# A change to a kernel

A Trainium2 kernel in Tile. Each change is traced through the code before it is run; then its result is given, and at the end why.

## The inputs

From the reference program:

~~~python
kernel_name = 'mk_sandwich_d1_jaxref_r4_b7be8c'
~~~

The reference program's inputs, by name, type and shape:

~~~text
L0_attn_x: float32 [2, 4096, 256]
L0_attn_W_in: float32 [1024, 256]
L0_attn_W_x: float32 [34, 512]
L0_attn_W_dt: float32 [512, 1]
L0_attn_b_dt: float32 [512]
L0_attn_A_log: float32 [512, 16]
L0_attn_B_bias: float32 [16]
L0_attn_C_bias: float32 [16]
L0_attn_B_norm_w: float32 [16]
L0_attn_C_norm_w: float32 [16]
L0_attn_rope_freqs: float32 [8]
L0_attn_D: float32 [512]
L0_attn_W_out: float32 [256, 512]
L0_ffn_ln1_g: float32 [256]
L0_ffn_ln1_b: float32 [256]
L0_ffn_w1: float32 [1024, 256]
L0_ffn_b1: float32 [1024]
L0_ffn_ln2_g: float32 [1024]
L0_ffn_ln2_b: float32 [1024]
L0_ffn_w2: float32 [256, 1024]
L0_ffn_b2: float32 [256]
~~~

## The kernel

This version passes the check below. Parts that the changes do not touch are left out, as marked.

~~~python
from contextlib import ExitStack
import concourse.bass as bass
import concourse.tile as tile
from concourse import mybir
from concourse.masks import make_identity
from concourse._compat import with_exitstack
F32 = mybir.dt.float32
AF = mybir.ActivationFunctionType
ALU = mybir.AluOpType
AX = mybir.AxisListType
PSUM = bass.MemoryType.PSUM
P = 128
G = 32
T = 512
NC4 = T // P
DM = 256
DI = 512
NJ = DI // P
NS = 16
NG = P // G
NQ = NS // NG
HID = 1024
NH = HID // P
LN_EPS = 1e-5
# ... lines 25 to 32 left out
def mamba_ffn_kernel(
    ctx: ExitStack,
    tc: tile.TileContext,
    x: bass.AP,
    w_inT: bass.AP,
    w_xT: bass.AP,
    w_dt: bass.AP,
    b_dt: bass.AP,
    a_log: bass.AP,
    b_bias: bass.AP,
    c_bias: bass.AP,
    b_norm: bass.AP,
    c_norm: bass.AP,
    rope_freqs: bass.AP,
    d_skip: bass.AP,
    w_outT: bass.AP,
    ln1_g: bass.AP,
    ln1_b: bass.AP,
    w1T: bass.AP,
    b1: bass.AP,
    ln2_g: bass.AP,
    ln2_b: bass.AP,
    w2T: bass.AP,
    b2: bass.AP,
    out: bass.AP,
):
    nc = tc.nc
    B, L, _ = x.shape
    NBLK = L // T
    NB = B * NBLK
    const = ctx.enter_context(tc.tile_pool(name="const", bufs=1))
    small = ctx.enter_context(tc.tile_pool(name="small", bufs=2))
    p1 = ctx.enter_context(tc.tile_pool(name="p1", bufs=1))
    scan = ctx.enter_context(tc.tile_pool(name="scan", bufs=2))
    ps_da = ctx.enter_context(tc.tile_pool(name="ps_da", bufs=4, space=PSUM))
    ps_y = ctx.enter_context(tc.tile_pool(name="ps_y", bufs=1, space=PSUM))
    ps_mm = ctx.enter_context(tc.tile_pool(name="ps_mm", bufs=2, space=PSUM))
    ps_ff = ctx.enter_context(tc.tile_pool(name="ps_ff", bufs=1, space=PSUM))
    ctx.enter_context(tc.manual_schedule())
    special = nc.scalar.activation
    def mm_tile(shape, name):
        return ps_mm.tile(shape, F32, tag="mm", name=name)
    def tokens(ap, k):
# ... lines 76 to 85 stand in the diff
    nc.vector.tensor_scalar_mul(nident, ident, -1.0)
    fold = const.tile([P, G], F32, name="fold")
    nc.vector.tensor_add(fold, ident[:, 0:G], ident[:, G : 2 * G])
    nc.vector.tensor_add(fold, fold, ident[:, 2 * G : 3 * G])
# ... lines 90 to 101 stand in the diff
    nc.scalar.dma_start(wx, w_xT.rearrange("(j p) s -> p j s", p=P))
    wo = const.tile([P, NJ, DM], F32, name="wo")
    nc.gpsimd.dma_start(wo, w_outT.rearrange("(j p) m -> p j m", p=P))
    def column(src, n, name):
# ... lines 106 to 114 stand in the diff
    g2 = column(ln2_g, NH, "g2")
    lb2 = column(ln2_b, NH, "lb2")
    b1c = column(b1, NH, "b1c")
    bcbias = const.tile([P, 2, NS], F32, name="bcbias")
    nc.gpsimd.dma_start(bcbias[:, 0, :], b_bias.partition_broadcast(P))
    nc.gpsimd.dma_start(bcbias[:, 1, :], c_bias.partition_broadcast(P))
    bcnorm = const.tile([P, 2, NS], F32, name="bcnorm")
    nc.gpsimd.dma_start(bcnorm[:, 0, :], b_norm.partition_broadcast(P))
    nc.gpsimd.dma_start(bcnorm[:, 1, :], c_norm.partition_broadcast(P))
    b2bc = const.tile([P, DM], F32, name="b2bc")
    nc.gpsimd.dma_start(b2bc, b2.partition_broadcast(P))
    aneg = const.tile([P, NJ, NQ, NG], F32, name="aneg")
    for n in range(NG):
        for j in range(NJ):
            nc.sync.dma_start(
                aneg[n * G : (n + 1) * G, j],
                bass.AP(
                    tensor=a_log.tensor,
                    offset=a_log.offset + j * P * NS + n,
                    ap=[[NS, G], [NG, NQ], [G * NS, NG], [1, 1]],
                ),
            )
    freqs = const.tile([P, NS // 2], F32, name="freqs")
    nc.gpsimd.dma_start(freqs, rope_freqs.partition_broadcast(P))
    def decay_rates():
        special(aneg, aneg, AF.Exp)
        nc.vector.tensor_scalar(aneg, aneg, -1.0, -A_FLOOR, ALU.mult, ALU.min)
    def centre_out():
        wom = small.tile([P, NJ], F32, tag="rows", name="wom")
        nc.vector.tensor_reduce(wom, wo, AX.X, ALU.add)
        nc.vector.tensor_scalar_mul(wom, wom, 1.0 / DM)
        for j in range(NJ):
            nc.vector.tensor_scalar_sub(wo[:, j, :], wo[:, j, :], wom[:, j : j + 1])
    w1q = const.tile([P, 2, HID], F32, name="w1q")
    w2q = const.tile([P, NH, DM + 1], F32, name="w2q")
    def ternary(src, wide, nk, width):
# ... lines 151 to 153 left out
        def load():
            nc.sync.dma_start(
                w.rearrange("p (k n) -> p k n", k=nk), src.rearrange("(k p) n -> p k n", p=P)
            )
        def magnitude():
            rows = small.tile([P, 1], F32, tag="rows", name="rows")
            nc.scalar.activation(q, w, AF.Abs, accum_out=rows)
            t["rows"] = rows
        def total():
            tot = mm_tile([P, 1], "tot")
            nc.tensor.matmul(tot, lhsT=ones, rhs=t["rows"], start=True, stop=True)
            t["tot"] = tot
        def scales():
            mean = small.tile([P, 1], F32, tag="mean", name="mean")
            nc.vector.tensor_scalar(mean, t["tot"], 1.0 / (DM * HID), 1e-5, ALU.mult, ALU.max)
            t["scale"] = small.tile([P, 1], F32, tag="scale", name="scale")
            nc.vector.reciprocal(t["scale"], mean)
            t["inv"] = small.tile([P, 1], F32, tag="inv", name="inv")
            nc.vector.reciprocal(t["inv"], t["scale"])
        def round_():
            nc.vector.tensor_scalar(q, w, t["scale"], ROUND, ALU.mult, ALU.add)
            nc.vector.tensor_scalar(q, q, ROUND, -1.0, ALU.subtract, ALU.max)
        def clip():
            nc.vector.tensor_scalar(q, q, 1.0, t["inv"], ALU.min, ALU.mult)
# ... lines 178 to 181 left out
        return w.rearrange("p (k n) -> p k n", k=nk), [
            load, magnitude, total, scales, round_, clip, apart, together,
        ]
    def weights_1(wide):
        w, steps = ternary(w1T, wide, 2, HID)
        t = {}
        def offsets():
            t["pb"] = mm_tile([P, NH], "pb1")
            for f in range(NH):
# ... lines 191 to 203 left out
    def weights_2(wide):
        w, steps = ternary(w2T, wide, NH, DM)
        t = {}
        def offsets():
            t["pb"] = mm_tile([P, DM], "pb2")
            for f in range(NH):
                nc.tensor.matmul(
                    t["pb"],
                    lhsT=lb2[:, f : f + 1].to_broadcast([P, P]),
                    rhs=w[:, f, :],
                    start=(f == 0),
                    stop=(f == NH - 1),
                )
        def gains():
            nc.vector.tensor_add(b2bc, t["pb"], b2bc)
            for f in range(NH):
                nc.vector.tensor_scalar_mul(w[:, f, :], w[:, f, :], g2[:, f : f + 1])
        def hidden_mean():
            t["pm"] = mm_tile([P, DM], "pm")
            for f in range(NH):
                nc.tensor.matmul(
                    t["pm"], lhsT=ones, rhs=w[:, f, :], start=(f == 0), stop=(f == NH - 1)
                )
        def centre():
            m = p1.tile([P, DM], F32, tag="junk", name="m2")
            nc.vector.tensor_scalar_mul(m, t["pm"], 1.0 / HID)
            nc.vector.tensor_sub(w, w, m[:, None, :].to_broadcast([P, NH, DM]))
        def output_mean():
            wm = small.tile([P, NH + 1], F32, tag="wm", name="wm", bufs=1)
            nc.vector.tensor_reduce(wm[:, 0:NH], w, AX.X, ALU.add)
            nc.vector.tensor_reduce(wm[:, NH : NH + 1], b2bc, AX.X, ALU.add)
            nc.vector.tensor_scalar_mul(wm, wm, 1.0 / DM)
            t["wm"] = wm
        def finish():
            wm = t["wm"]
            for f in range(NH):
                nc.vector.tensor_scalar_sub(w2q[:, f, 0:DM], w[:, f, :], wm[:, f : f + 1])
            nc.vector.tensor_scalar_sub(b2bc, b2bc, wm[:, NH : NH + 1])
# ... lines 242 to 248 stand in the diff
            self.src, self.scale, self.eps, self.name = src, scale, eps, name
            self.mv = small.tile([P, NC4, 2], F32, tag="mv", name=f"mv_{name}")
            self.st = small.tile([P, NC4, 6], F32, tag="st", name=f"st_{name}")
        def stats(self, cs):
            for c in cs:
# ... lines 254 to 266 stand in the diff
                nc.scalar.activation(
                    self.o[:, c, :],
                    self.src[:, c, :],
                    AF.Identity,
                    bias=self.nm[:, c : c + 1],
                    scale=self.rs[:, c : c + 1],
                )
        def turn(self, kk):
            if kk == 0:
                self.oT = p1.tile([P, 2, T], F32, tag="oT", name=f"oT_{self.name}")
                self.pt = {}
            self.pt[kk] = mm_tile([P, T], f"pt_{self.name}_{kk}")
            for c in range(NC4):
                nc.tensor.transpose(
                    self.pt[kk][:, c * P : (c + 1) * P],
                    self.o[:, c, kk * P : (kk + 1) * P],
                    ident,
                )
        def evict(self, kk):
            nc.scalar.copy(self.oT[:, kk, :], self.pt[kk])
    class Block:
        pass
    def new_block(k):
        s = Block()
# ... lines 291 to 299 stand in the diff
        for kk in range(2):
            nc.tensor.matmul(
                s.pz[e],
                lhsT=wi[:, kk, e * P : (e + 1) * P],
                rhs=s.na.oT[:, kk, :],
                start=(kk == 0),
                stop=(kk == 1),
            )
    def keep(s, e):
        if e == 0:
            s.xp = p1.tile([P, NJ, T], F32, tag="xp", name=f"xp_{s.k}")
            s.zs = {}
        if e >= NJ:
            s.zs[e - NJ] = p1.tile([P, T], F32, tag="zs", name=f"zs_{s.k}_{e - NJ}", bufs=8)
        nc.scalar.copy(s.xp[:, e, :] if e < NJ else s.zs[e - NJ], s.pz.pop(e))
    def silu_x(s):
        special(s.xp, s.xp, AF.Silu)
        s.xlast = small.tile([P, NJ], F32, tag="xlast", name=f"xlast_{s.k}")
        nc.scalar.copy(s.xlast, s.xp[:, :, T - 1])
    def silu_z(s, js):
        for j in js:
            special(s.zs[j], s.zs[j], AF.Silu)
    def bc_project(s, cs):
        if cs[0] == 0:
            s.pbc = ps_ff.tile([P, NC4, 2 * NS + 2], F32, tag="ff", name=f"pbc_{s.k}")
        for c in cs:
            for j in range(NJ):
                nc.tensor.matmul(
                    s.pbc[:, c, :],
                    lhsT=s.xp[:, j, c * P : (c + 1) * P],
                    rhs=wx[:, j, :],
                    start=(j == 0),
# ... lines 332 to 346 stand in the diff
        nc.vector.tensor_scalar_max(s.lam, s.pbc[:, :, 2 * NS + 1], -87.0)
        s.bc = small.tile([P, NC4, 2, NS], F32, tag="bc", name=f"bc_{k}")
        nc.vector.tensor_add(
            s.bc,
            s.pbc[:, :, 0 : 2 * NS].rearrange("p c (s n) -> p c s n", s=2),
            bcbias[:, None, :, :].to_broadcast([P, NC4, 2, NS]),
        )
    def bc_square(s):
        special(s.lam, s.lam, AF.Exp, scale=-1.0)
# ... lines 356 to 365 stand in the diff
    def bc_scale(s):
        flat = s.bc.rearrange("p c s n -> p (c s) n")
        nc.gpsimd.tensor_mul(flat, flat, s.ms[:, :, None].to_broadcast([P, NC4 * 2, NS]))
        nc.gpsimd.tensor_mul(s.bc, s.bc, bcnorm[:, None, :, :].to_broadcast([P, NC4, 2, NS]))
# ... lines 370 to 417 stand in the diff
        nc.vector.tensor_scalar_sub(tn, turns, ROUND)
        for part in (PI2_HI, PI2_MID, PI2_LO):
            nc.vector.scalar_tensor_tensor(ang, tn, -part, ang, ALU.mult, ALU.add)
        nc.vector.tensor_scalar(s.ang, ang, -3.1415925, 3.1415925, ALU.max, ALU.min)
    def sines(s):
        k = s.k
        s.sn = small.tile([P, NC4, H], F32, tag="sn", name=f"sn_{k}")
        s.cs = small.tile([P, NC4, H], F32, tag="cs", name=f"cs_{k}")
        special(s.sn, s.ang, AF.Sin)
        special(s.cs, s.ang, AF.Sin, scale=0.5)
    def rotate_a(s):
        k, sn, cs = s.k, s.sn, s.cs
        nc.gpsimd.tensor_mul(cs, cs, cs)
        nc.gpsimd.tensor_scalar(cs, cs, -2.0, 1.0, ALU.mult, ALU.add)
        pairs = s.bc.rearrange("p c s (h two) -> p c s h two", two=2)
        ve, vo = pairs[:, :, :, :, 0], pairs[:, :, :, :, 1]
        snb = sn[:, :, None, :].to_broadcast([P, NC4, 2, H])
        csb = cs[:, :, None, :].to_broadcast([P, NC4, 2, H])
        s.tt = [
            small.tile([P, NC4, 2, H], F32, tag=f"t{i}", name=f"t{i}_{k}", bufs=1)
            for i in range(4)
        ]
        nc.gpsimd.tensor_mul(s.tt[0], ve, csb)
        nc.gpsimd.tensor_mul(s.tt[1], vo, snb)
        nc.gpsimd.tensor_mul(s.tt[2], ve, snb)
# ... lines 443 to 450 stand in the diff
        nc.gpsimd.tensor_mul(s.bdotc, s.rot[:, :, 0:NS], s.rot[:, :, NS : 2 * NS])
# ... lines 452 to 499 stand in the diff
        for m in range(2):
            t = scan.tile([P, T], F32, tag="bc"[m], name=f"{'bc'[m]}_{s.k}_{q}", bufs=5)
            for n in range(NG):
                nc.sync.dma_start(
                    t[n * G : (n + 1) * G, :],
                    s.bc_d[m * NS + NG * q + n, :].partition_broadcast(G),
                )
            pair.append(t)
        s.bcq[q] = pair
    def load_last(s):
        s.blast = scan.tile([P, NQ], F32, tag="blast", name=f"blast_{s.k}")
        for n in range(NG):
            nc.sync.dma_start(
                s.blast[n * G : (n + 1) * G, :],
                bass.AP(
                    tensor=s.bc_d.tensor,
                    offset=s.bc_d.offset + n * T + T - 1,
                    ap=[[0, G], [NG * T, NQ], [1, 1]],
# ... lines 518 to 531 stand in the diff
        if s.first:
            s.ini[j] = None
            return
# ... lines 535 to 541 stand in the diff
        s.ini[j] = ini
    das, us, prs, late = {}, {}, {}, []
    def unit_da(s, j, q, c):
        da = ps_da.tile([P, T], F32, tag="da", name=f"da_{s.k}_{j}_{q}_{c}")
        special(da, s.ch[j, "dtr"][:, c, :], AF.Exp, scale=aneg[:, j, q, c : c + 1])
# ... lines 547 to 553 stand in the diff
        da, u = das.pop((s.k, j, q, c)), us.pop((s.k, j, q, c))
        ini = 0.0 if s.ini[j] is None else s.ini[j][:, q, c : c + 1]
        last = s.hl[:, j, q, c : c + 1]
        pr = scan.tile([P, T], F32, tag="pr", name=f"pr_{name}", bufs=6)
        prs[s.k, j, q, c] = pr
        if c < 2:
            nc.vector.tensor_tensor_scan(da, da, u, ini, ALU.mult, ALU.add)
            nc.vector.tensor_mul(pr, da, s.bcq[q][1])
            nc.vector.tensor_copy(last, da[:, T - 1 : T])
        else:
            g = scan.tile([P, T], F32, tag="g", name=f"g_{name}", bufs=3)
            nc.vector.tensor_tensor_scan(g, da, u, ini, ALU.mult, ALU.add)
            def product():
                nc.gpsimd.tensor_mul(pr, g, s.bcq[q][1])
                nc.scalar.copy(last, g[:, T - 1 : T])
            late.append(product)
    def sum_states(s, j, q):
        if q == 0:
            s.y = ps_y.tile([P, T], F32, tag="y", name=f"y_{s.k}_{j}")
            nc.tensor.matmul(s.y, lhsT=nident, rhs=s.dx[j], start=True, stop=False)
        for c in range(NG):
            nc.tensor.matmul(
                s.y[c * G : (c + 1) * G, :],
                lhsT=fold,
                rhs=prs.pop((s.k, j, q, c)),
                start=False,
                stop=(q == NQ - 1),
# ... lines 581 to 583 left out
    def out_project(s, h):
        s.p2[h] = mm_tile([P, 2, DM], f"po_{s.k}_{h}")
        for i in range(2):
            c = 2 * h + i
            for j in range(NJ):
                nc.tensor.matmul(
                    s.p2[h][:, i, :],
# ... lines 591 to 593 left out
                    stop=(j == NJ - 1),
                )
    def out_square(s, h):
        ss = small.tile([P, 2], F32, tag="ss", name=f"ss_{s.k}_{h}")
        for i in range(2):
            junk = p1.tile([P, DM], F32, tag="junk", name=f"junk_{s.k}_{h}_{i}")
            nc.scalar.activation(junk, s.p2[h][:, i, :], AF.Square, accum_out=ss[:, i : i + 1])
        s.ff["ss", h] = ss
    def out_power(s, h):
        s.ff["rs", h] = small.tile([P, 2], F32, tag="rso", name=f"rso_{s.k}_{h}")
        power(s.ff["rs", h], s.ff["ss", h], 1.0 / DM, LN_EPS)
    def residual(s, h):
        po, rs = s.p2.pop(h), s.ff["rs", h]
        for i in range(2):
            xc = s.x[:, 2 * h + i, :]
            nc.vector.scalar_tensor_tensor(xc, po[:, i, :], rs[:, i : i + 1], xc, ALU.mult, ALU.add)
    def ffn_1(s, f):
        s.ph[f] = mm_tile([P, T], f"ph_{s.k}_{f}")
        for kk in range(2):
            nc.tensor.matmul(
                s.ph[f],
                lhsT=w1q[:, kk, f * P : (f + 1) * P],
                rhs=s.nh.oT[:, kk, :],
# ... lines 617 to 619 left out
    def ffn_keep(s, f):
        if f == 0:
            s.h1 = p1.tile([P, NH, T], F32, tag="h1", name=f"h1_{s.k}")
        nc.scalar.activation(s.h1[:, f, :], s.ph.pop(f), AF.Identity, bias=b1c[:, f : f + 1])
    def gelu(s):
        for h in range(2):
            fs = slice(4 * h, 4 * h + 4)
            special(s.h1[:, fs, :], s.h1[:, fs, :], AF.Gelu)
    def ffn_2(s, c):
        po = ps_ff.tile([P, DM + 1 + P], F32, tag="ff", name=f"pf_{s.k}_{c}")
        for f in range(NH):
            gT = s.h1[:, f, c * P : (c + 1) * P]
            nc.tensor.matmul(
                po[:, 0 : DM + 1],
                lhsT=gT,
                rhs=w2q[:, f, :],
                start=(f == 0),
                stop=(f == NH - 1),
                skip_group_check=True,
            )
            nc.tensor.matmul(
                po[:, DM + 1 :],
                lhsT=gT,
                rhs=gT,
                start=False,
                stop=(f == NH - 1),
                skip_group_check=True,
            )
        s.ff["po"] = po
    def ffn_sums(s, c):
        k, po = s.k, s.ff["po"]
        junk = p1.tile([P, DM], F32, tag="junk", name=f"junk2_{k}_{c}")
        ss = small.tile([P, 2], F32, tag="ssf", name=f"ssf_{k}_{c}")
# ... lines 653 to 663 stand in the diff
        o = s.o2[:, c, :]
        nc.vector.scalar_tensor_tensor(
            o, s.ff["po"][:, 0:DM], s.ff["rs"], b2bc, ALU.mult, ALU.add
        )
    def ffn_square(s, c):
        s.ff["so"] = small.tile([P, 1], F32, tag="so", name=f"so_{s.k}_{c}")
        junk = p1.tile([P, DM], F32, tag="junk", name=f"junk_{s.k}_{c}")
        nc.scalar.activation(junk, s.o2[:, c, :], AF.Square, accum_out=s.ff["so"])
    def ffn_power(s, c):
        s.ff["rg"] = small.tile([P, 1], F32, tag="rsg", name=f"rsg_{s.k}_{c}")
        power(s.ff["rg"], s.ff["so"], 1.0 / DM, LN_EPS)
    def finish(s, c):
        nc.vector.scalar_tensor_tensor(
            s.x[:, c, :], s.o2[:, c, :], s.ff["rg"], s.x[:, c, :], ALU.mult, ALU.add
        )
        if c == NC4 - 1:
            nc.sync.dma_start(tokens(out, s.k), s.x)
    def plan_ahead(s, prev):
        t = []
        def at(u, f, *args):
            t.append((u, len(t), lambda: f(*args)))
        def begin():
            s.na = Norm(s.xpre, 1.0, LN_EPS, f"a{s.k}")
        at(0, begin)
# ... lines 688 to 694 stand in the diff
        at(8, lambda: s.na.turn(1))
        at(9, lambda: s.na.evict(0))
        at(10, lambda: s.na.evict(1))
        for e in range(2 * NJ):
            at(11 + e, project, s, e)
            at(12 + e, keep, s, e)
        at(17, silu_x, s)
        at(19, bc_project, s, (0, 1))
        at(20, bc_project, s, (2, 3))
# ... lines 704 to 740 stand in the diff
        return sorted(t, key=lambda p: p[:2])
    def plan_behind(s):
        t = []
        def at(u, f, *args):
            t.append((u, len(t), lambda: f(*args)))
        def begin():
            s.x = x_load(s.k, "xpost")
        def norm():
            s.nh = Norm(s.x, 1.0 + LN_EPS, LN_EPS * LN_EPS, f"h{s.k}")
        at(0, begin)
        for h in range(2):
            at(5 + 2 * h, out_project, s, h)
            at(8 + 2 * h, out_square, s, h)
            at(9 + 2 * h, out_power, s, h)
            at(11 + 2 * h, residual, s, h)
        at(12, norm)
# ... lines 757 to 763 stand in the diff
        at(21, lambda: s.nh.turn(1))
# ... lines 765 to 775 stand in the diff
            at(u + 6, ffn_square, s, c)
            at(u + 7, ffn_power, s, c)
            at(u + 9, finish, s, c)
        return sorted(t, key=lambda p: p[:2])
    def plan_weights():
        wide = p1.tile([P, NH, T], F32, tag="h1", name="wide")
        t = []
        for i, f in enumerate([centre_out] + weights_1(wide) + weights_2(wide)):
            t.append((1 + 2 * i, i, f))
        return t
    units = [(k, j, q, c) for k in range(NB) for j in range(NJ) for q in range(NQ) for c in range(NG)]
    NU = NJ * NQ * NG
    issued = {"da": 0, "u": 0}
    def ahead(m, what, make):
        while issued[what] < min(m, len(units)):
            k, j, q, c = units[issued[what]]
            make(blocks[k], j, q, c)
            issued[what] += 1
    def run(plans, unit):
        for plan in plans:
            while plan and plan[0][0] <= unit:
                plan.pop(0)[2]()
    blocks = {0: new_block(0)}
# ... lines 799 to 805 stand in the diff
        if k + 1 < NB:
            nxt = blocks[k + 1] = new_block(k + 1)
            nxt.xpre = xnext
            plans.append(plan_ahead(nxt, cur))
        plans.append(plan_behind(prev) if prev is not None else plan_weights())
        for m in range(NU):
            j, q, c = m // (NQ * NG), m // NG % NQ, m % NG
            if q == 0 and c == 0:
                if j == 0:
                    initial(cur, prev, 0)
                if j < NJ - 1:
                    load_ch(cur, j + 1, "dtr")
                    load_ch(cur, j + 1, "vr")
            if q == NQ - 1 and c == 0 and j < NJ - 1:
                initial(cur, prev, j + 1)
            base = k * NU + m
            ahead(base + 4, "da", unit_da)
            ahead(base + 5, "u", unit_u)
            for f in late:
                f()
            late.clear()
            unit_scan(cur, j, q, c)
            if c == 2 and base > NG:
                kk, jj, qq, _ = units[base - 2 - NG]
                sum_states(blocks[kk], jj, qq)
            if c == 0 and base > 2 * NG:
                kk, jj, qq, _ = units[base - 2 * NG]
# ... lines 833 to 840 stand in the diff
        f()
    sum_states(cur, NJ - 1, NQ - 1)
    gate(cur, NJ - 1)
    run([plan_behind(cur)], 2 * NU)
_INS = [
    ("L0_attn_x", False),
    ("L0_attn_W_in", True),
    ("L0_attn_W_x", True),
    ("L0_attn_W_dt", False),
    ("L0_attn_b_dt", False),
    ("L0_attn_A_log", False),
    ("L0_attn_B_bias", False),
    ("L0_attn_C_bias", False),
    ("L0_attn_B_norm_w", False),
    ("L0_attn_C_norm_w", False),
    ("L0_attn_rope_freqs", False),
    ("L0_attn_D", False),
    ("L0_attn_W_out", True),
    ("L0_ffn_ln1_g", False),
    ("L0_ffn_ln1_b", False),
    ("L0_ffn_w1", True),
    ("L0_ffn_b1", False),
    ("L0_ffn_ln2_g", False),
# ... lines 864 to 867 left out
def kernel(**inputs):
# ... lines 869 to 875 left out
    for name, turned in _INS:
        a = _np.asarray(inputs[name])
        a = _np.ascontiguousarray(a.T if turned else a)
        arrays[f"in_{name}_dram"] = a
        args.append(nc.dram_tensor(f"in_{name}_dram", a.shape, _mybir.dt.from_np(a.dtype), kind="ExternalInput").ap())
    shape = arrays["in_L0_attn_x_dram"].shape
    args.append(nc.dram_tensor("out_0_dram", shape, F32, kind="ExternalOutput").ap())
# ... lines 883 to 886 left out
~~~

## The check

Each version is built for the chip and then run in the instruction-level simulator with its race detector on. The run must end, and the outputs must be finite and agree with the reference within bounds. A version can fail by a data race, a semaphore race, a deadlock, NaN or inf, wrong values, a read of memory that it has not written, or a refusal by the build. The simulator fills memory that was never written with NaN and refuses most reads of bytes that still belong to an earlier tile. Tile gives a tile its slot at its first write; tiles of one tag take their slots in the order in which the code first writes them, while other ready work may be reordered; a deadlock over slots is found when the kernel is built.

## Change 1, to the kernel above

~~~diff
--- before.py
+++ after.py
@@ -76,10 +76,14 @@
         b, t0 = k // NBLK, (k % NBLK) * T
         return ap[b, t0 : t0 + T, :].rearrange("(c p) d -> p c d", p=P)
     def x_load(k, tag):
-        xt = p1.tile([P, NC4, DM], F32, tag=tag, name=f"{tag}_{k}")
+        if tag == "h1":
+            xt = p1.tile([P, NH, T], F32, tag="h1", name=f"xpre_{k}")
+            xt = xt[:, 0:2, :].rearrange("p a (b d) -> p (a b) d", d=DM)
+        else:
+            xt = p1.tile([P, NC4, DM], F32, tag=tag, name=f"{tag}_{k}")
         nc.sync.dma_start(xt, tokens(x, k))
         return xt
-    xpre0 = x_load(0, "xpre")
+    xpre0 = x_load(0, "h1")
     ident = const.tile([P, P], F32, name="ident")
     make_identity(nc, ident)
     nident = const.tile([P, P], F32, name="nident")
@@ -90,12 +94,40 @@
     nc.vector.tensor_add(fold, fold, ident[:, 3 * G : 4 * G])
     ones = const.tile([P, P], F32, name="ones")
     nc.gpsimd.memset(ones, 1.0)
-    meancol = const.tile([P, 1], F32, name="meancol")
-    nc.gpsimd.memset(meancol, 1.0 / DI)
     mhalf = const.tile([P, 8], F32, name="mhalf")
     nc.gpsimd.memset(mhalf, -0.5)
-    rtmp = const.tile([P, 2, T + 1], F32, name="rtmp")
-    nc.gpsimd.memset(rtmp, 0.0)
+    zcol = const.tile([P, 1], F32, name="zcol")
+    nc.gpsimd.memset(zcol, 0.0)
+    def ones_where(name, base):
+        t = const.tile([P, P], F32, name=name)
+        nc.gpsimd.memset(t, 0.0)
+        nc.gpsimd.affine_select(
+            out=t,
+            in_=t,
+            compare_op=ALU.not_equal,
+            fill=1.0,
+            base=base,
+            pattern=[[-1, P]],
+            channel_multiplier=1,
+        )
+        return t
+    shift = ones_where("shift", 1)
+    wrap = ones_where("wrap", 1 - P)
+    upto = const.tile([P, P], F32, name="upto")
+    nc.gpsimd.affine_select(
+        out=upto,
+        in_=ones,
+        compare_op=ALU.is_ge,
+        fill=0.0,
+        base=0,
+        pattern=[[1, P]],
+        channel_multiplier=-1,
+    )
+    dtrow = const.tile([2, T], F32, name="dtrow")
+    nc.gpsimd.memset(dtrow, 1.0)
+    wbdt = const.tile([2, DI], F32, name="wbdt")
+    nc.sync.dma_start(wbdt[0:1, :], w_dt.rearrange("d o -> o d"))
+    nc.sync.dma_start(wbdt[1:2, :], b_dt[None, :])
     wi = const.tile([P, 2, 2 * DI], F32, name="wi")
     nc.sync.dma_start(wi, w_inT.rearrange("(k p) e -> p k e", p=P))
     wx = const.tile([P, NJ, 2 * NS + 2], F32, name="wx")
@@ -106,9 +138,6 @@
         t = const.tile([P, n], F32, name=name)
         nc.scalar.dma_start(t, src.rearrange("(j p) -> p j", p=P))
         return t
-    wdt = const.tile([P, NJ], F32, name="wdt")
-    nc.scalar.dma_start(wdt, w_dt.rearrange("(j p) o -> p (j o)", p=P))
-    bdt = column(b_dt, NJ, "bdt")
     dsk = column(d_skip, NJ, "dsk")
     g1 = column(ln1_g, 2, "g1")
     lb1 = column(ln1_b, 2, "lb1")
@@ -242,7 +271,7 @@
             nc.vector.memset(w2q[:, :, DM : DM + 1], 1.0)
         return steps + [offsets, gains, hidden_mean, centre, output_mean, finish]
     def power(dst, src, scale, eps):
-        nc.vector.tensor_scalar(dst, src, scale, eps, ALU.mult, ALU.add)
+        nc.gpsimd.tensor_scalar(dst, src, scale, eps, ALU.mult, ALU.add)
         nc.gpsimd.tensor_tensor(dst, dst, mhalf[:, : dst.shape[1]], ALU.pow)
     class Norm:
         def __init__(self, src, scale, eps, name):
@@ -254,13 +283,11 @@
                 nc.vector.bn_stats(self.st[:, c, :], self.src[:, c, :])
                 nc.vector.bn_aggr(self.mv[:, c, :], self.st[:, c, :])
         def power(self):
+            self.nm = small.tile([P, NC4], F32, tag="nm", name=f"nm_{self.name}")
+            nc.gpsimd.tensor_scalar(self.nm, self.mv[:, :, 0], -1.0, None, ALU.mult)
             self.rs = small.tile([P, NC4], F32, tag="rs", name=f"rs_{self.name}")
             power(self.rs, self.mv[:, :, 1], self.scale, self.eps)
-        def shift(self):
-            self.nm = small.tile([P, NC4], F32, tag="nm", name=f"nm_{self.name}")
-            nc.vector.scalar_tensor_tensor(
-                self.nm, self.mv[:, :, 0], -1.0, self.rs, ALU.mult, ALU.mult
-            )
+            nc.gpsimd.tensor_mul(self.nm, self.nm, self.rs)
             self.o = p1.tile([P, NC4, DM], F32, tag="o", name=f"o_{self.name}")
         def apply(self, cs):
             for c in cs:
@@ -291,9 +318,10 @@
         s.k, s.first = k, k % NBLK == 0
         s.bc_d = tc.dram_tile([2 * NS, T], F32, name=f"bc_d_{k}")
         s.dt_d = tc.dram_tile([DI, T], F32, name=f"dt_d_{k}")
-        s.v_d = tc.dram_tile([DI, T + 1], F32, name=f"v_d_{k}")
-        s.pz, s.dt, s.dx, s.vs, s.ph, s.bcq, s.ch, s.ini = {}, {}, {}, {}, {}, {}, {}, {}
-        s.p2, s.ff = {}, {}
+        s.v_d = tc.dram_tile([DI, T], F32, name=f"v_d_{k}")
+        s.c4_d = tc.dram_tile([DI], F32, name=f"c4_d_{k}")
+        s.pz, s.dtT, s.dx, s.vs, s.ph, s.bcq, s.ch, s.ini = {}, {}, {}, {}, {}, {}, {}, {}
+        s.p2, s.ff, s.pq, s.ps = {}, {}, {}, {}
         return s
     def project(s, e):
         s.pz[e] = mm_tile([P, T], f"pz_{s.k}_{e}")
@@ -332,15 +360,23 @@
                     stop=(j == NJ - 1),
                 )
     def dt_project(s):
-        s.pdt = ps_ff.tile([P, T], F32, tag="ff", name=f"pdt_{s.k}")
+        s.pdt = ps_ff.tile([1, T], F32, tag="ff", name=f"pdt_{s.k}")
         for j in range(NJ):
             nc.tensor.matmul(
                 s.pdt,
-                lhsT=wx[:, j, 2 * NS : 2 * NS + 1].to_broadcast([P, P]),
+                lhsT=wx[:, j, 2 * NS : 2 * NS + 1],
                 rhs=s.xp[:, j, :],
                 start=(j == 0),
                 stop=(j == NJ - 1),
             )
+    def dt_row(s):
+        nc.scalar.copy(dtrow[0:1, :], s.pdt)
+    def dt_spread(s, c):
+        pool, tag = ((ps_ff, "ff"), (ps_mm, "mm"), (ps_mm, "mm"), (ps_ff, "ff"))[c]
+        s.pq[c] = pool.tile([P, DI], F32, tag=tag, name=f"pq_{s.k}_{c}")
+        nc.tensor.matmul(
+            s.pq[c], lhsT=dtrow[:, c * P : (c + 1) * P], rhs=wbdt, start=True, stop=True
+        )
     def bc_take(s):
         k = s.k
         s.lam = small.tile([P, NC4], F32, tag="lam", name=f"lam_{k}")
@@ -356,10 +392,12 @@
         s.sq = small.tile([P, NC4, 2, NS], F32, tag="sq", name=f"sq_{s.k}", bufs=1)
         nc.gpsimd.tensor_mul(s.sq, s.bc, s.bc)
     def bc_power(s):
-        nc.vector.tensor_scalar_add(s.lam, s.lam, 1.0)
+        nc.gpsimd.tensor_scalar(s.lam, s.lam, 1.0, None, ALU.add)
         nc.vector.reciprocal(s.lam, s.lam)
         if s.first:
             nc.vector.memset(s.lam[0:1, 0:1], 1.0)
+        s.rem = small.tile([P, NC4], F32, tag="rem", name=f"rem_{s.k}")
+        nc.gpsimd.tensor_scalar(s.rem, s.lam, -1.0, 1.0, ALU.mult, ALU.add)
         s.ms = small.tile([P, NC4 * 2], F32, tag="ms", name=f"ms_{s.k}")
         nc.vector.tensor_reduce(s.ms, s.sq.rearrange("p c s n -> p (c s) n"), AX.X, ALU.add)
         power(s.ms, s.ms, 1.0 / NS, RMS_EPS)
@@ -370,48 +408,50 @@
     def softplus(s):
         if s.k == 0:
             special(freqs, freqs, AF.Softplus)
-        for j in range(NJ):
-            dt = p1.tile([P, T], F32, tag="dt", name=f"dt_{s.k}_{j}", bufs=4)
-            special(dt, s.pdt, AF.Softplus, bias=bdt[:, j : j + 1], scale=wdt[:, j : j + 1])
-            nc.sync.dma_start(s.dt_d[j * P : (j + 1) * P, :], dt)
-            s.dt[j] = dt
-    def dt_mean(s):
-        s.pmean = ps_ff.tile([1, T], F32, tag="ff", name=f"pmean_{s.k}")
-        for j in range(NJ):
+            nc.vector.tensor_scalar_mul(freqs, freqs, 1.0 / DI)
+        s.msum = small.tile([P, NC4], F32, tag="msum", name=f"msum_{s.k}")
+        for c in range(NC4):
+            if c == 3:
+                dt_spread(s, c)
+            dt = p1.tile([P, DI], F32, tag="dtT", name=f"dtT_{s.k}_{c}", bufs=4)
+            special(dt, s.pq.pop(c), AF.Softplus, accum_out=s.msum[:, c : c + 1])
+            s.dtT[c] = dt
+    def dt_sum(s, prev):
+        s.pa = ps_ff.tile([P, 4, NC4, H], F32, tag="ff", name=f"pa_{s.k}")
+        acc = s.pa[:, 3, 0, 0:NC4]
+        def add(c0, lhsT, rhs, start=False, stop=False):
             nc.tensor.matmul(
-                s.pmean, lhsT=meancol, rhs=s.dt[j], start=(j == 0), stop=(j == NJ - 1)
-            )
-    def dt_sum(s, prev):
-        s.cum = small.tile([1, T], F32, tag="cum", name=f"cum_{s.k}", bufs=1)
-        nc.vector.tensor_tensor_scan(
-            s.cum,
-            ones[0:1, 0:1].to_broadcast([1, T]),
-            s.pmean,
-            0.0 if s.first else prev.total,
-            ALU.mult,
-            ALU.add,
-        )
-        s.total = small.tile([1, 1], F32, tag="total", name=f"total_{s.k}")
-        nc.vector.tensor_copy(s.total, s.cum[:, T - 1 : T])
+                acc[:, c0:], lhsT=lhsT, rhs=rhs, start=start, stop=stop, skip_group_check=True
+            )
+        add(0, upto, s.msum, start=True)
+        for c in range(NC4 - 1):
+            n = NC4 - 1 - c
+            add(c + 1, ones, s.msum[:, c : c + 1].to_broadcast([P, n]), stop=s.first and n == 1)
+        if not s.first:
+            last = ident[:, P - 1 : P].to_broadcast([P, P])
+            add(0, last, prev.cum[:, NC4 - 1 : NC4].to_broadcast([P, NC4]), stop=True)
+    def dt_turn(s, j):
+        s.pz["dt"] = mm_tile([P, T], f"pdtj_{s.k}_{j}")
+        for c in range(NC4):
+            nc.tensor.transpose(
+                s.pz["dt"][:, c * P : (c + 1) * P], s.dtT[c][:, j * P : (j + 1) * P], ident
+            )
+    def dt_keep(s, j):
+        dt = p1.tile([P, T], F32, tag="dt", name=f"dt_{s.k}_{j}", bufs=2)
+        nc.scalar.copy(dt, s.pz.pop("dt"))
+        nc.sync.dma_start(s.dt_d[j * P : (j + 1) * P, :], dt)
     H = NS // 2
-    def dt_turn(s):
-        s.pa = ps_ff.tile([P, 3, NC4, H], F32, tag="ff", name=f"pa_{s.k}")
-        for c in range(NC4):
-            nc.tensor.matmul(
-                s.pa[:, 2, c, 0:1],
-                lhsT=s.cum[0:1, c * P : (c + 1) * P],
-                rhs=ones[0:1, 0:1],
-                start=True,
-                stop=True,
-            )
     def angles(s):
         k, pa = s.k, s.pa
         ang, turns = pa[:, 0], pa[:, 1]
         tn = small.tile([P, NC4, H], F32, tag="turns", name=f"tn_{k}", bufs=1)
         s.ang = small.tile([P, NC4, H], F32, tag="ang", name=f"ang_{k}")
+        acc = pa[:, 3, 0, 0:NC4]
+        s.cum = small.tile([P, NC4], F32, tag="cum", name=f"cum_{k}")
+        nc.vector.tensor_copy(s.cum, acc)
         nc.vector.tensor_mul(
             ang,
-            pa[:, 2, :, 0:1].to_broadcast([P, NC4, H]),
+            acc[:, :, None].to_broadcast([P, NC4, H]),
             freqs[:, None, :].to_broadcast([P, NC4, H]),
         )
         nc.vector.tensor_scalar(turns, ang, INV_2PI, ROUND, ALU.mult, ALU.add)
@@ -443,8 +483,8 @@
         nc.gpsimd.tensor_mul(s.tt[3], vo, csb)
     def rotate_b(s):
         k, tt = s.k, s.tt
-        s.rot = small.tile([P, NC4, 2 * NS + 1], F32, tag="rot", name=f"rot_{k}")
-        rp = s.rot[:, :, 0 : 2 * NS].rearrange("p c (s h two) -> p c s h two", s=2, two=2)
+        s.rot = small.tile([P, NC4, 2 * NS], F32, tag="rot", name=f"rot_{k}")
+        rp = s.rot.rearrange("p c (s h two) -> p c s h two", s=2, two=2)
         nc.gpsimd.tensor_sub(rp[:, :, :, :, 0], tt[0], tt[1])
         nc.gpsimd.tensor_add(rp[:, :, :, :, 1], tt[2], tt[3])
         s.bdotc = small.tile([P, NC4, NS], F32, tag="bdotc", name=f"bdotc_{k}", bufs=1)
@@ -452,48 +492,91 @@
     def bc_turn(s):
         s.prot = mm_tile([2 * NS, T], f"prot_{s.k}")
         for c in range(NC4):
-            nc.tensor.transpose(s.prot[:, c * P : (c + 1) * P], s.rot[:, c, 0 : 2 * NS], ident)
+            nc.tensor.transpose(s.prot[:, c * P : (c + 1) * P], s.rot[:, c, :], ident)
     def bc_store(s):
-        nc.vector.tensor_reduce(s.rot[:, :, 2 * NS], s.bdotc, AX.X, ALU.add)
         bct = p1.tile([2 * NS, T], F32, tag="bct", name=f"bct_{s.k}")
         nc.scalar.copy(bct, s.prot)
         nc.sync.dma_start(s.bc_d, bct)
-    def spread_row(s, col, name):
-        row = mm_tile([P, T], name)
+    def dot_sum(s):
+        s.dot = small.tile([P, NC4], F32, tag="dot", name=f"dot_{s.k}")
+        nc.vector.tensor_reduce(s.dot, s.bdotc, AX.X, ALU.add)
+    def dot_shift(s):
+        s.pdot = mm_tile([P, NC4], f"pdot_{s.k}")
+        nc.tensor.matmul(s.pdot, lhsT=shift, rhs=s.dot, start=True, stop=False, skip_group_check=True)
+        nc.tensor.matmul(
+            s.pdot[:, 1:NC4],
+            lhsT=wrap,
+            rhs=s.dot[:, 0 : NC4 - 1],
+            start=False,
+            stop=True,
+            skip_group_check=True,
+        )
+    def dot_take(s):
+        s.remdot = small.tile([P, NC4], F32, tag="remdot", name=f"remdot_{s.k}")
+        nc.vector.tensor_mul(s.remdot, s.pdot, s.rem)
+    def diagonal(s, col, name):
+        t = p1.tile([P, NC4, P], F32, tag="dg", name=f"{name}_{s.k}", bufs=2)
+        nc.gpsimd.tensor_mul(
+            t,
+            ident[:, None, :].to_broadcast([P, NC4, P]),
+            col[:, :, None].to_broadcast([P, NC4, P]),
+        )
+        return t
+    def diag_lam(s):
+        s.dlam = diagonal(s, s.lam, "dlam")
+    def diag_rem(s):
+        s.drem = diagonal(s, s.rem, "drem")
+    def diag_dot(s):
+        s.ddot = diagonal(s, s.remdot, "ddot")
+    def turned(s, ps, j, diag, back, start):
         for c in range(NC4):
+            lo = max(0, c * P - back)
+            skip = lo - (c * P - back)
             nc.tensor.matmul(
-                row[:, c * P : (c + 1) * P],
-                lhsT=col(c).to_broadcast([P, P]),
-                rhs=ident,
+                ps[:, lo : c * P - back + P],
+                lhsT=s.dtT[c][:, j * P : (j + 1) * P],
+                rhs=diag[:, c, skip:],
+                start=start and c == 0,
+                stop=(c == NC4 - 1),
+                skip_group_check=True,
+            )
+    def weigh(s, j):
+        s.ps[j] = mm_tile([P, T], f"ps_{s.k}_{j}")
+        turned(s, s.ps[j], j, s.dlam, 0, True)
+        turned(s, s.ps[j], j, s.drem, 1, False)
+    def weigh_x(s, j):
+        v = p1.tile([P, T], F32, tag="v", name=f"v_{s.k}_{j}", bufs=2)
+        nc.vector.tensor_mul(v, s.ps.pop(j), s.xp[:, j, :])
+        nc.sync.dma_start(s.v_d[j * P : (j + 1) * P, :], v)
+    def over(s):
+        s.po4 = mm_tile([P, NJ], f"po4_{s.k}")
+        for j in range(NJ):
+            nc.tensor.matmul(
+                s.po4[:, j : j + 1],
+                lhsT=s.dtT[0][:, j * P : (j + 1) * P],
+                rhs=s.drem[:, 0, 0:1],
                 start=True,
                 stop=True,
             )
-        return row
-    def lam_row(s, h):
-        s.plam = spread_row(s, lambda c: s.lam[:, c : c + 1], f"plam_{s.k}_{h}")
-        s.scr = mm_tile([P, T], f"scr_{s.k}_{h}")
-    def dot_row(s, h):
-        s.pdot = spread_row(s, lambda c: s.rot[:, c, 2 * NS : 2 * NS + 1], f"pdot_{s.k}_{h}")
-    def weigh(s, j):
-        r = rtmp[:, j % 2, :]
-        nc.vector.tensor_mul(s.scr, s.plam, s.dt[j])
-        nc.vector.tensor_sub(r[:, 0:T], s.dt[j], s.scr)
-        v = p1.tile([P, T + 1], F32, tag="v", name=f"v_{s.k}_{j}", bufs=2)
-        nc.vector.tensor_add(v[:, 0:T], s.scr, r[:, 1 : T + 1])
-        s.vs[j] = v
-    def weigh_x(s, prev, j):
-        v = s.vs[j]
-        nc.gpsimd.tensor_mul(v[:, 0:T], v[:, 0:T], s.xp[:, j, :])
-        if s.first:
-            nc.gpsimd.memset(v[:, T : T + 1], 0.0)
-        else:
-            nc.gpsimd.tensor_mul(v[:, T : T + 1], rtmp[:, j % 2, 0:1], prev.xlast[:, j : j + 1])
-        nc.sync.dma_start(s.v_d[j * P : (j + 1) * P, :], v)
+    def over_x(s, prev):
+        c4 = small.tile([P, NJ], F32, tag="c4", name=f"c4_{s.k}")
+        nc.vector.tensor_mul(c4, s.po4, prev.xlast)
+        nc.sync.dma_start(s.c4_d.rearrange("(j p) -> p j", p=P), c4)
     def skip(s, j):
-        nc.vector.tensor_mul(s.scr, s.pdot, rtmp[:, j % 2, 1 : T + 1])
-        s.dx[j] = p1.tile([P, T], F32, tag="dx", name=f"dx_{s.k}_{j}", bufs=5)
+        s.ps[j] = mm_tile([P, T], f"pw_{s.k}_{j}")
+        turned(s, s.ps[j], j, s.ddot, 1, True)
+        nc.tensor.matmul(
+            s.ps[j][:, T - 1 : T],
+            lhsT=ident,
+            rhs=zcol,
+            start=False,
+            stop=True,
+            skip_group_check=True,
+        )
+    def skip_x(s, j):
+        s.dx[j] = p1.tile([P, T], F32, tag="dx", name=f"dx_{s.k}_{j}", bufs=4)
         nc.vector.scalar_tensor_tensor(
-            s.dx[j], s.scr, dsk[:, j : j + 1], s.xp[:, j, :], ALU.subtract, ALU.mult
+            s.dx[j], s.ps.pop(j), dsk[:, j : j + 1], s.xp[:, j, :], ALU.subtract, ALU.mult
         )
     def load_bc(s, q):
         pair = []
@@ -518,14 +601,25 @@
                 ),
             )
     def load_ch(s, j, what):
-        width, src = (T, s.dt_d) if what == "dtr" else (T + 1, s.v_d)
-        t = scan.tile([P, NG, width], F32, tag=what, name=f"{what}_{s.k}_{j}")
+        src = s.dt_d if what == "dtr" else s.v_d
+        t = scan.tile([P, NG, T], F32, tag=what, name=f"{what}_{s.k}_{j}")
         for n in range(NG):
             nc.sync.dma_start(
                 t[n * G : (n + 1) * G],
                 src[j * P : (j + 1) * P, :].rearrange("(c i) t -> i c t", i=G),
             )
         s.ch[j, what] = t
+    def load_over(s):
+        s.over = scan.tile([P, NJ, NG], F32, tag="over", name=f"over_{s.k}")
+        for n in range(NG):
+            nc.sync.dma_start(
+                s.over[n * G : (n + 1) * G],
+                bass.AP(
+                    tensor=s.c4_d.tensor,
+                    offset=s.c4_d.offset,
+                    ap=[[1, G], [P, NJ], [G, NG], [1, 1]],
+                ),
+            )
     def initial(s, prev, j):
         if j == 0:
             s.hl = scan.tile([P, NJ, NQ, NG], F32, tag="hl", name=f"hl_{s.k}")
@@ -535,7 +629,7 @@
         ini = scan.tile([P, NQ, NG], F32, tag="ini", name=f"ini_{s.k}_{j}")
         nc.gpsimd.tensor_mul(
             ini,
-            s.ch[j, "vr"][:, :, T][:, None, :].to_broadcast([P, NQ, NG]),
+            s.over[:, j][:, None, :].to_broadcast([P, NQ, NG]),
             prev.blast[:, :, None].to_broadcast([P, NQ, NG]),
         )
         nc.gpsimd.tensor_add(ini, ini, prev.hl[:, j])
@@ -547,7 +641,7 @@
         das[s.k, j, q, c] = da
     def unit_u(s, j, q, c):
         u = scan.tile([P, T], F32, tag="u", name=f"u_{s.k}_{j}_{q}_{c}", bufs=5)
-        nc.gpsimd.tensor_mul(u, s.ch[j, "vr"][:, c, 0:T], s.bcq[q][0])
+        nc.gpsimd.tensor_mul(u, s.ch[j, "vr"][:, c, :], s.bcq[q][0])
         us[s.k, j, q, c] = u
     def unit_scan(s, j, q, c):
         name = f"{s.k}_{j}_{q}_{c}"
@@ -653,11 +747,12 @@
         nc.vector.scalar_tensor_tensor(
             junk[:, 0:P], po[:, DM + 1 :], 1.0 / HID, ident, ALU.mult, ALU.mult, accum_out=ss[:, 0:1]
         )
-        m = small.tile([P, 1], F32, tag="mf", name=f"mf_{k}_{c}")
-        nc.vector.tensor_scalar_mul(m, po[:, DM : DM + 1], 1.0 / HID)
-        nc.vector.scalar_tensor_tensor(ss[:, 1:2], m, m, ss[:, 0:1], ALU.mult, ALU.subtract)
+        m = small.tile([P, 2], F32, tag="mf", name=f"mf_{k}_{c}")
+        nc.vector.tensor_scalar_mul(m[:, 0:1], po[:, DM : DM + 1], 1.0 / HID)
+        nc.gpsimd.tensor_mul(m[:, 1:2], m[:, 0:1], m[:, 0:1])
+        nc.gpsimd.tensor_sub(ss[:, 1:2], ss[:, 0:1], m[:, 1:2])
         s.ff["rs"] = small.tile([P, 1], F32, tag="rsf", name=f"rsf_{k}_{c}")
-        power(s.ff["rs"], ss[:, 1:2], -1.0, LN_EPS)
+        power(s.ff["rs"], ss[:, 1:2], 1.0, LN_EPS)
     def ffn_out(s, c):
         if c == 0:
             s.o2 = p1.tile([P, NC4, DM], F32, tag="o", name=f"o2_{s.k}")
@@ -688,7 +783,6 @@
         at(0, lambda: s.na.stats((0, 1)))
         at(1, lambda: s.na.stats((2, 3)))
         at(2, lambda: s.na.power())
-        at(4, lambda: s.na.shift())
         at(5, lambda: s.na.apply((0, 1)))
         at(6, lambda: s.na.apply((2, 3)))
         at(8, lambda: s.na.turn(0))
@@ -704,37 +798,42 @@
         at(22, bc_take, s)
         at(22, dt_project, s)
         at(23, bc_square, s)
-        at(25, bc_power, s)
+        at(24, bc_power, s)
+        at(24, dt_row, s)
+        at(25, dt_spread, s, 0)
+        at(25, dt_spread, s, 1)
+        at(26, dt_spread, s, 2)
         at(26, softplus, s)
         at(28, bc_scale, s)
-        at(30, dt_mean, s)
-        at(32, dt_sum, s, prev)
-        at(33, dt_turn, s)
-        at(34, angles, s)
-        at(40, sines, s)
-        at(40, silu_z, s, range(NJ))
-        at(41, rotate_a, s)
-        at(42, rotate_b, s)
-        at(44, bc_turn, s)
-        at(45, bc_store, s)
-        at(45, lam_row, s, 0)
-        at(46, weigh, s, 0)
-        at(47, weigh_x, s, prev, 0)
-        at(48, weigh, s, 1)
-        at(49, weigh_x, s, prev, 1)
-        at(49, dot_row, s, 0)
-        at(50, skip, s, 0)
-        at(51, skip, s, 1)
-        at(52, lam_row, s, 1)
-        at(53, weigh, s, 2)
-        at(54, weigh_x, s, prev, 2)
-        at(55, weigh, s, 3)
-        at(56, weigh_x, s, prev, 3)
-        at(56, dot_row, s, 1)
-        at(57, skip, s, 2)
-        at(59, skip, s, 3)
+        at(28, dt_sum, s, prev)
+        for j in range(NJ):
+            at(29 + j, dt_turn, s, j)
+            at(30 + j, dt_keep, s, j)
+        at(30, angles, s)
+        at(30, diag_lam, s)
+        at(32, diag_rem, s)
+        at(34, sines, s)
+        at(34, silu_z, s, range(NJ))
+        at(35, rotate_a, s)
+        at(36, rotate_b, s)
+        at(38, bc_turn, s)
+        at(38, dot_sum, s)
+        at(39, bc_store, s)
+        at(39, dot_shift, s)
+        at(40, dot_take, s)
+        for j in range(NJ):
+            at(40 + 2 * j, weigh, s, j)
+            at(42 + 2 * j, weigh_x, s, j)
+        if not s.first:
+            at(48, over, s)
+            at(49, over_x, s, prev)
+            at(52, load_over, s)
+        at(48, diag_dot, s)
+        for j in range(NJ):
+            at(50 + 2 * j, skip, s, j)
+            at(52 + 2 * j, skip_x, s, j)
         at(48, load_ch, s, 0, "dtr")
-        at(50, load_ch, s, 0, "vr")
+        at(49, load_ch, s, 0, "vr")
         for q in range(NQ):
             at(49 + 4 * q, load_bc, s, q)
         at(60, load_last, s)
@@ -757,7 +856,6 @@
         at(12, lambda: s.nh.stats((0, 1)))
         at(14, lambda: s.nh.stats((2, 3)))
         at(15, lambda: s.nh.power())
-        at(17, lambda: s.nh.shift())
         at(18, lambda: s.nh.apply((0, 1)))
         at(19, lambda: s.nh.apply((2, 3)))
         at(21, lambda: s.nh.turn(0))
@@ -765,11 +863,11 @@
         at(22, lambda: s.nh.evict(0))
         at(23, lambda: s.nh.evict(1))
         for f in range(NH):
-            at(24 + f, ffn_1, s, f)
-            at(25 + f, ffn_keep, s, f)
-        at(34, gelu, s)
+            at(27 + f, ffn_1, s, f)
+            at(28 + f, ffn_keep, s, f)
+        at(38, gelu, s)
         for c in range(NC4):
-            u = 37 + 5 * c
+            u = 40 + 5 * c
             at(u, ffn_2, s, c)
             at(u + 3, ffn_sums, s, c)
             at(u + 5, ffn_out, s, c)
@@ -799,7 +897,7 @@
     blocks[0].xpre = xpre0
     run([plan_ahead(blocks[0], None)], NU)
     decay_rates()
-    xnext = x_load(1, "xpre")
+    xnext = x_load(1, "h1")
     for k in range(NB):
         cur, prev = blocks[k], blocks.get(k - 1)
         plans = []
@@ -833,8 +931,8 @@
                 if qq == NQ - 1:
                     gate(blocks[kk], jj)
             run(plans, m)
-            if m == 10 and k + 2 < NB:
-                xnext = x_load(k + 2, "xpre")
+            if m == 59 and k + 2 < NB:
+                xnext = x_load(k + 2, "h1")
         run(plans, 2 * NU)
         blocks.pop(k - 2, None)
     for f in late:
~~~

### Trace

1. The diff in order.
 - `x_load`: with tag "h1" it takes a [P, NH, T] tile under p1 tag "h1" (bufs=1) and views a third of it; `xpre` loses its own slot.
 - Constants: `meancol`, `rtmp`, `wdt`, `bdt` go; `zcol`, `shift`, `wrap`, `upto`, `dtrow`, `wbdt` come.
 - `power`, `Norm.power`: arithmetic moves to gpsimd; `shift()` is folded in.
 - `new_block`: `v_d` narrows, `c4_d` is new.
 - `dt_project`, `dt_row`, `dt_spread`, `softplus`, `dt_sum`, `dt_turn`, `dt_keep`, `angles`: dt is made transposed, in tags "ff" and "mm".
 - `dot_*`, `diag_*`, `turned`, `weigh`, `over`, `skip`: the weighting goes through PE.
 - `load_ch`, `load_over`, `initial`, `unit_u`, `ffn_sums`: new widths and operands.
 - Plans: new unit numbers; later x loads become `x_load(k + 2, "h1")` at m == 59.

2. Constants. `upto` is first written by `affine_select` reading `ones`, filled just above by a memset. `dtrow` is set to 1.0 on both rows before `dt_row` overwrites row 0; `wbdt` rows 0 and 1 come from two DMAs. Every matmul operand's bytes are written under its own name. Closed.

3. `power` on gpsimd: do its operands reach PSUM, which GpSimd cannot touch by the Trainium skill's PSUM page? The sources are `mv`, `ms`, `ss` and `so`, all `small` tiles in SBUF. In `ffn_sums`, vector reads `po[:, DM : DM + 1]` into `m[:, 0:1]`; gpsimd then reads `m` and `ss`, not `po`. The old form gave m²−ss with scale −1.0, the new one ss−m² with 1.0: equal. `nm` = −mean, then times `rs`: the same value as before.

4. PSUM slots of the dt path. Tag "ff" has one slot: `pbc` (unit 19) is last read by `bc_take` (22); `pdt` (22) by `dt_row` (24); `pq_0` (25) by `softplus` (26). Inside `softplus`, `dt_spread(s, 3)` is issued after the c=0 activation, so the slot can come free. `pa` follows at 28. `pq_1` and `pq_2` hold both "mm" slots from 25 and 26; both are read at 26, before `ffn_1` at 27. No cycle there.

5. `dt_turn`/`dt_keep`: at unit 30, keep(0) was appended before turn(1), so `pz.pop("dt")` empties before it is refilled. `weigh`/`weigh_x`: at 42, `weigh_x(0)` precedes `weigh(1)`. `skip`/`skip_x` follow the same pattern at 52.

6. `turned` by numbers. back=0: c=0 covers 0:128 and c=3 covers 384:512; the start flag clears the bank's bits and the rest overwrite, then the back=1 products add. back=1: c=0 has lo=0, skip=1, columns 0:127; c=1 covers 127:255; c=3 covers 383:511. Column 511 gets only the lam term in `weigh`, and the zero product in `skip`. The missing rem term enters through `over_x` and `initial`, from `drem[:, 0, 0:1]` times `prev.xlast`. The values hold.

7. Tag "h1": who takes its single slot, in order? `xpre_0` is read entirely by `plan_ahead(blocks[0], None)`, run to the end before `x_load(1, "h1")`. So `xpre_1` gets the slot next. Its readers are in plan_ahead of block 1, run inside k=0: `stats` at 0 and 1, `apply((0, 1))` at 5, `apply((2, 3))` at 6.

8. The next user: in the same k=0 loop `prev` is None, so `plan_weights()` runs, and `wide = p1.tile([P, NH, T], F32, tag="h1", name="wide")` is the third tile. Its steps stand at `1 + 2 * i`: `centre_out` at 1, `load` at 3, `magnitude` at 5, `total` at 7. The binding of `w` to `wide` is in left-out lines 151 to 153, but `w.rearrange("p (k n) -> p k n", k=nk)` and the argument `wide` fit no other buffer.

9. Does `load` at unit 3 get the slot? It is a DMA into `wide`, the tile's first write, and must wait until `xpre_1` has no readers left. The last is `apply((2, 3))` at 6, a ScalarE activation on `self.src[:, c, :]`. The load therefore waits for an instruction issued three units later. That alone is survivable if ScalarE can reach it.

10. ScalarE's queue, in issue order. Plans run in list order, ahead before weights. Unit 5: `apply((0, 1))`, then `magnitude`, which is `nc.scalar.activation(q, w, AF.Abs, accum_out=rows)` and reads `wide`. Unit 6: `apply((2, 3))`. The Trainium skill's TensorE page states that ACT is strict FIFO. So `magnitude` waits for `load`; `load` waits for `xpre_1` to be released; the release waits for `apply((2, 3))`; and that stands behind `magnitude`. The chain closes on itself.

11. Does something break the cycle? With the old separate "xpre" tag, the load of `wide` did not depend on any xpre reader. The pool has bufs=1 and no override on "h1". The other escape is a reorder that puts `apply((2, 3))` ahead of `magnitude`. The kernel enters `tc.manual_schedule()` and lays out every unit by hand, which speaks for issue order being kept; its effect is not printed, so this remains the one doubt.

12. Later trips of the tag: `x_load(k + 2, "h1")` at m=59 follows the last `ffn_2` read of `h1` at 55, and `ffn_keep(0)` at 28 follows `apply` at 6. Those are ordered correctly; only the k=0 trip with `wide` has the new user ahead of the old reader.

13. Other checks. `load_over` at 52 follows `over_x` at 49, both through DRAM tile `c4_d`, in time for `initial` of the next k. `dx` with 4 buffers holds the four j tiles of a block; block k+1's first `skip_x` at 52 needs dx_0 of block k, last read at q=0 of j=0. That closes.

14. Forecast: the weighting algebra, the operand rules and the PSUM tags hold. The shared "h1" slot forms a slot cycle between `load`, `magnitude` and `apply((2, 3))`, certain if program order is kept on ScalarE. It would be met at the build, before any values exist.

Verdict before the run: it deadlocks (chance of passing: 23 in 100).

### Result

The version deadlocked.

~~~text
DeadlockException: Deadlock detected!
Tile u_0_0_3_2_708 (needed by I-709, InstTensorTensor from kernel.py::644) is waiting for a slot of tag 'u' of pool 'scan' (bufs=5); all of that tag's slots are held by u_0_0_2_1_634, u_0_0_2_2_646, u_0_0_2_3_661, u_0_0_3_0_672, u_0_0_3_1_693.
Tile wide_539 (needed by I-621, InstDMACopy from kernel.py::184) is waiting for a slot of tag 'h1' of pool 'p1' (bufs=1); all of that tag's slots are held by xpre_1_533.
If the tiles on a line above must be live at the same time, raise bufs= for their tag or give some of them another tag.
  line 981, in kernel: with _tile.TileContext(nc) as tc:
~~~

## Trying a fix

Steps 8 to 10 found it: wide_539 waits for tag 'h1' (bufs=1), held by xpre_1_533. The u_0_0_3_2_708 line is fallout: unit 9's decay, issued at 6, stands behind `magnitude` on ScalarE, so `unit_scan` never frees u_0_0_2_1_634. The weight plan must start after xpre_1's last reader.

~~~diff
--- before.py
+++ after.py
@@ -880,5 +880,5 @@
         t = []
         for i, f in enumerate([centre_out] + weights_1(wide) + weights_2(wide)):
-            t.append((1 + 2 * i, i, f))
+            t.append((5 + 2 * i, i, f))
         return t
     units = [(k, j, q, c) for k in range(NB) for j in range(NJ) for q in range(NQ) for c in range(NG)]
~~~

The first `load` moves to unit 7 and `magnitude` to 9, both behind `apply((2, 3))` at 6, while the shared slot stays. The shift also moves the weight plan's "mm" tiles: `total` to 11, beside one project tile at a time. The plan's end depends on left-out lines; with two own steps in `weights_1` it is 53, before the x load at 59. Values that the deadlock hid remain the main risk. Chance of passing: 80 in 100.

The patched version passed the check.

The run confirms that the patched order builds and that the values behind the deadlock pass; the patched version was not run on a chip. The patch cures the fault: the shared slot stays, and every weight step comes four units later. The try put the need too strictly: `centre_out`, now at 5, still comes before `apply((2, 3))` at 6, and harmlessly, since it does not touch the slot; what had to move behind that reader on ScalarE is `magnitude`. The end at unit 53 rests on a guessed count of left-out steps.

## Why change 1 failed

A tile in a one-slot tag can be written only after the last reader of the tile before it. That is Tile's release rule, and the failed build bears it out. The closing link is in-order issue on ScalarE, from the Trainium skill's TensorE page; that the manual schedule keeps this order is inferred. Before the change `xpre` had its own tag, so `wide` never waited for it.

On a chip. The build stops while the instructions are being ordered, so no program exists and nothing reaches a chip.

The trace in hindsight. The forecast was right, and by the real cause; steps 7 to 10 decided it. One detail of step 1 is false: `xt[:, 0:2, :]` of a [P, NH, T] tile with NH = 8 is a quarter of it, not a third; nothing later rests on that fraction.

Step 8 rested on left-out lines for the binding of `w`; the message settles it by naming `wide_539` as the tile that an InstDMACopy needs. Step 11's doubt about `tc.manual_schedule()` is settled to this extent: no reorder rescued the version. Step 13 followed the release of dx_0 only, not of the other three dx tiles; the patched version keeps those lines and passes. The trace did not foresee the message's 'u' line, which likely follows from the same stall.

To carry over. When a tile moves into a one-slot tag already used by another, list the unit numbers of the old tile's last readers and of the new tile's first write and its users, and check that no access of the new tile stands, on an in-order engine, ahead of such a reader on that same engine or of an instruction that such a reader waits for.
